# A change to a kernel

A Trainium2 kernel in raw Bass. Each change is traced through the code before it is run; then its result is given, and at the end why.

## The inputs

The reference program's inputs, by name, type and shape:

~~~text
L0_attn_x: float32 [2, 1024, 128]
L0_attn_Wq: float32 [128, 128]
L0_attn_bq: float32 [128]
L0_attn_Wk: float32 [128, 128]
L0_attn_bk: float32 [128]
L0_attn_Wv: float32 [128, 128]
L0_attn_bv: float32 [128]
L0_attn_Wp: float32 [128, 128]
L0_attn_bp: float32 [128]
L0_attn_rel_bias_table: float32 [32, 16]
L0_ffn_Wr: float32 [128, 8]
L0_ffn_norm_w: float32 [8, 128]
L0_ffn_Wg: float32 [8, 128, 256]
L0_ffn_Wu: float32 [8, 128, 256]
L0_ffn_Wd: float32 [8, 256, 128]
L0_ffn_f_norm: float32 [128]
L0_ffn_fWg: float32 [128, 64]
L0_ffn_fWu: float32 [128, 64]
L0_ffn_fWd: float32 [64, 128]
~~~

## The kernel

This version passes the check below. Parts that the changes do not touch are left out, as marked.

~~~python
from contextlib import ExitStack
import concourse.bass as bass
from concourse import mybir
F32 = mybir.dt.float32
BF16 = mybir.dt.bfloat16
U32 = mybir.dt.uint32
I32 = mybir.dt.int32
ALU = mybir.AluOpType
ACT = mybir.ActivationFunctionType
AX = mybir.AxisListType
P = 128
B, T, C = 2, 1024, 128
H, D = 16, 8
TPB = T // P
TT = B * TPB
HG = 4
NG = B * H // HG
CH = 4
NCH = TT // CH
CW = CH * P
NB = 32
NV = 3 * P
QK_ROWS = 9 * D
M_ROW = QK_ROWS
VW = 32
E_NUM, FF, F4, CAP = 8, 256, 64, 512
STACK_IN = 6 * 16
WARM_FIRST, WARM_STACK = 8, 8
NBUF = 3
PBUF = 4
ROW = C + 4
SCALE = float(D) ** -0.5
LN_EPS, RMS_EPS = 1e-5, 1e-6
FAR = 1.0e6
BIG = 3.0e38
UNITS = [(0, 0), (0, 1), (0, 2), (0, 3), (1, 0), (1, 4), (1, 1), (1, 5), (1, 2), (1, 6), (1, 3), (1, 7)]
NU = len(UNITS)
SUNITS = [(0, (0, 1, 2, 3))] + [(t, hs) for t in (1, 2, 3) for hs in ((0, 1), (2, 3))] \
    + [(t, (g,)) for t in (4, 5, 6, 7) for g in range(HG)]
AV_LAG = 3
AV_AT = [0, 3, 1, 0, 4, 4, 3, 2, 3, 4, 3, 2]
Y_AT = (10, 4)
S_AT = [0, 0, 2, 3, 5, 7, 12, 13, 18, 21, 24, 25, 28, 30, 32, 34, 38, 40, 41, 44, 46, 48, 50]
M_AT = 58
def first_col(qb, kt):
    return max(0, kt - CH * qb) * P
def near(qb, kt):
    lo, hi = max(kt, CH * qb), min(kt + 2, CH * qb + CH)
    return (lo - CH * qb) * P, (hi - CH * qb) * P, (lo - kt) * P
NEAR = [n for n, u in enumerate(UNITS) if near(*u)[0] < near(*u)[1]]
NN = len(NEAR)
def s_offset(t, k):
    return k * (t + 1) * P if t < 2 else k * 512
SPANS = [(0, TPB), (TPB, TT)]
SPAN_ENDS = {end // CH - 1: i for i, (_, end) in enumerate(SPANS)}
SPAN_STARTS = {first: i for i, (first, _) in enumerate(SPANS)}
TOKENS_AT = {0: [("A", 0), ("A", 1)], 1: [("B", 0), ("B", 1)], 5: [("C", 0), ("C", 1)], 6: [("D", 0)],
             9: [("A", 2), ("X", 0), ("E", 0)], 10: [("NEAR", 10)], 11: [("NEAR", 11), ("B", 2)]}
LAST_NEAR = [10, 11]
TOKENS_LAST = [("A", 3), ("B", 3), ("F", 0), ("F", 1), ("C", 2), ("C", 3), ("D", 1), ("X", 1), ("E", 1),
               ("F", 2), ("F", 3), ("G", 0), ("G", 1), ("G", 2), ("G", 3)]
def exp_plan(last):
    out = []
    for u in range(NU):
        back = -1 if u < AV_LAG else 0
        tile = (u - AV_LAG) % NU
        items = [("ST", u, g) for g in range(HG)]
        av = [("AV", tile, back)]
        if tile == NU - 1 or tile == CH - 1:
            av.append(("EVAC", 1 if tile == NU - 1 else 0, back))
        items[AV_AT[u]:AV_AT[u]] = av
        if u == Y_AT[1]:
            items.append(("Y", 1, -1))
        if u == Y_AT[0] - 2 * last:
            items.append(("Y", 0, 0))
        out += items
    return out
def plan(prev, do_s, do_t, last):
    out = []
    for n, item in enumerate(exp_plan(last) + [None]):
        if do_s:
            out += [("S", su) for su in range(len(SUNITS)) if S_AT[su] == n]
            if n == M_AT:
                out.append(("M",))
        if item and do_t and (prev or item[0] == "ST" or item[-1] == 0):
            out.append(item)
        if last and item and item[0] == "ST" and item[2] == HG - 1:
            out += TOKENS_AT.get(item[1], [])
    if last:
        out += [("AV", t, 0) for t in range(NU - AV_LAG, NU)] + [("EVAC", 1, 0), ("Y", 1, 0)]
    return out
def positive(v):
    return not isinstance(v, int) or v > 0
def layer_kernel(nc, x, Wq, bq, Wk, bk, Wv, bv, Wp, bp, table, Wr, norm_w, Wg, Wu, Wd, f_norm,
                 fWg, fWu, fWd, c_wide, c_onehot, c_mask, c_rows, c_ones, out):
    ctx = ExitStack()
    with ctx:
        def sb(name, shape, dt=F32):
            return ctx.enter_context(nc.sbuf_tensor(name, shape, dt))
        def sem(name):
            return ctx.enter_context(nc.semaphore(name))
        q_parts = nc.dram_tensor("q_parts", [NG, 3, D, HG * T], BF16, kind="Internal")
        k_parts = nc.dram_tensor("k_parts", [NG, 3, D, HG * T], BF16, kind="Internal")
        g_vec = nc.dram_tensor("g_vec", [H, P, NV], F32, kind="Internal")
        r_vec = nc.dram_tensor("r_vec", [H, P, NV], BF16, kind="Internal")
        slots = nc.dram_tensor("slots", [E_NUM * CAP, ROW], F32, kind="Internal")
        ps_slot = ctx.enter_context(nc.psum_tensor("ps_slot", [P, 2, 1024], F32))
        ps_st = ctx.enter_context(nc.psum_tensor("ps_st", [P, 3, 512], F32))
        ps_av = ctx.enter_context(nc.psum_tensor("ps_av", [P, 512], F32))
        wide = sb("wide", [P, 2 * T + 4 * P + E_NUM + TT])
        cos_t, sin_t = wide[:, 0:T], wide[:, T:2 * T]
        ident = wide[:, 2 * T:2 * T + P]
        below = wide[:, 2 * T + P:2 * T + 2 * P]
        swap = wide[:, 2 * T + 2 * P:2 * T + 4 * P]
        expert_no = wide[:, 2 * T + 4 * P:2 * T + 4 * P + E_NUM]
        token_no = wide[:, 2 * T + 4 * P + E_NUM:2 * T + 4 * P + E_NUM + TT]
        onehot = sb("onehot", [NB, 2 * NV])
        vmask = sb("vmask", [H, 2, NV])
        tab = sb("tab", [NB, H])
        ident_b = sb("ident_b", [P, P], BF16)
        below_b = sb("below_b", [P, P], BF16)
        ones_b = sb("ones_b", [P, P], BF16)
        x_sb = sb("x_sb", [P, TT, C])
        w_attn = sb("w_attn", [P, 8, C])
        bcol = sb("bcol", [P, 2])
        bcol_perm = sb("bcol_perm", [P, 4])
        bv_row = sb("bv_row", [P, C])
        bp_row = sb("bp_row", [P, C])
        stats = sb("stats", [P, TT, 6])
        mv = sb("mv", [P, TT, 2])
# ... lines 131 to 136 left out
        f_all = sb("f_all", [P, H * 2 * P])
        b_all = sb("b_all", [P, H * 2 * P], BF16)
# ... lines 139 to 157 left out
        g_sb = y_raw[0:H, 0, 0:NV]
        r_sb = y_raw[0:H, 1, 0:NV // 2].bitcast(BF16)
# ... lines 160 to 166 left out
        def stack_floats(st, buf, n):
            return st[:, buf, :, :].rearrange("p g t -> p (g t)").bitcast(F32).rearrange("p (e f) -> p e f", e=n)
        wg_all, wu_all = stack_floats(q_stack, 2, E_NUM), stack_floats(k_stack, 2, E_NUM)
        wd_all = stack_floats(k_stack, 0, 2 * E_NUM)
        def col(i, n=1):
            return small[:, i * TT:(i + n) * TT].rearrange("p (t k) -> p t k", k=n)
# ... lines 173 to 200 left out
        const_b = sem("const_b")
# ... lines 202 to 217 left out
        v_ps = sem("v_ps")
        v_done = sem("v_done")
        bswap_ps = sem("bswap_ps")
        bswap_sb = sem("bswap_sb")
        vec_ps = sem("vec_ps")
        vec_exp = sem("vec_exp")
        vec_done = sem("vec_done")
        vec_out = sem("vec_out")
        toep_in = sem("toep_in")
        xb_done = sem("xb_done")
        stack_in = [sem(f"stack_in{i}") for i in range(NBUF)]
        factors_in = [sem(f"factors_in{i}") for i in range(NBUF)]
        slot_full = sem("slot_full")
        slot_used = sem("slot_used")
        scores = sem("scores")
        exp_done = sem("exp_done")
        near_done = sem("near_done")
        last_near_done = sem("last_near_done")
        av_done = sem("av_done")
# ... lines 237 to 241 left out
        mrows_in = sem("mrows_in")
# ... lines 243 to 282 left out
        block = ctx.enter_context(nc.Block())
        def step_args(i):
            return [(2 + 3 * i + j, (2 + j) % NBUF, i + (2 + j) // NBUF) for j in range(3)]
        def slot_base(s):
            if isinstance(s, int) and s < 2:
                return 24 * s
            return 26 * s - 3
        def base_parity(s):
            return slot_base(s) % 2 if isinstance(s, int) else 1
        def load_tiles(eng, dst, vec):
            src = bass.AP(tensor=vec, offset=P - 1, ap=[[NV - 1, P], [P * NV, H], [1, 2 * P]])
            eng.dma_start(dst[:, :].rearrange("p (h c) -> p h c", h=H), src).then_inc(toep_in, 16)
        def load_group(eng, dst, src, n, buf, sems):
            w = HG * 2 * P
            eng.dma_start(dst[:, buf, :, :].rearrange("p g c -> p (g c)"),
                          src[:, bass.ds((n % (H // HG)) * w, w)]).then_inc(sems[buf], 16)
        @block.sync
        def _(sp):
            for c in range(NCH):
                sp.dma_start(x_sb[:, c * CH:(c + 1) * CH, :], x_tiles[:, c * CH:(c + 1) * CH, :]).then_inc(x_in[c], 16)
# ... lines 303 to 305 left out
            def store_parts(c):
                for i, dst in enumerate((q_parts, k_parts)):
                    sp.wait_ge(part_lo, 2 * c + i + 1)
                    for a in range(3):
                        n0, tok = (c // 2) * 4, (c % 2) * CW
                        ap = bass.AP(tensor=dst, offset=(n0 * 3 + a) * HG * D * T + tok,
                                     ap=[[3 * HG * D * T, 4], [T, HG * D], [1, CW]])
                        sp.dma_start(ap, part_f[i][c % 2][:, a, :]).then_inc(parts_out[i][c % 2], 16)
            sp.dma_start(bp_row[:, :], bass.AP(tensor=bp.tensor, offset=0, ap=[[0, P], [1, C]])).then_inc(late_in, 16)
            sp.dma_start(e_norm[:, :], norm_w.rearrange("e h -> h e"), allow_slow_non_contiguous=True).then_inc(late_in, 16)
            sp.dma_start(router[:, :], Wr[:, :]).then_inc(late_in, 16)
            sp.dma_start(fn_col[:, :], f_norm.rearrange("(p a) -> p a", a=1)).then_inc(late_in, 16)
            sp.dma_start(fw[:, 0:F4], fWg[:, :]).then_inc(fw_in, 16)
            sp.dma_start(fw[:, F4:2 * F4], fWu[:, :]).then_inc(fw_in, 16)
            sp.dma_start(fw[0:F4, 2 * F4:2 * F4 + C], fWd[:, :]).then_inc(fw_in, 16)
            def store_vector(dst, vec):
                src = bass.AP(tensor=vec.tensor, offset=vec.offset, ap=[list(vec.ap[0]), [0, P], [1, NV]])
                sp.dma_start(dst[:, :, :], src).then_inc(vec_out, 16)
            sp.wait_ge(vec_done, 2)
            store_vector(r_vec, r_sb)
            sp.wait_ge(zeroed, 2)
            sp.dma_start(k_stack[M_ROW:M_ROW + 3, :, :, :].rearrange("p a b c -> p (a b c)").bitcast(F32),
                         c_ones[0:3, :]).then_inc(ones_in, 16)
            sp.wait_ge(vec_out, 16)
            load_tiles(sp, b_all, r_vec)
            store_parts(0)
            store_parts(1)
            def load_stack(n, buf):
                for a in range(3):
                    sp.dma_start(q_stack[24 * a:24 * a + 24, buf, :, :].rearrange("p g t -> p (g t)"),
                                 bass.AP(tensor=q_parts, offset=n * (3 * HG * D * T) + a * (HG * D * T),
                                         ap=[[0, 3], [HG * T, D], [1, HG * T]])).then_inc(stack_in[buf], 16)
                sp.dma_start(k_stack[0:QK_ROWS, buf, :, :].rearrange("p g t -> p (g t)"),
                             bass.AP(tensor=k_parts, offset=n * (3 * HG * D * T),
                                     ap=[[0, 3], [HG * T, 3 * D], [1, HG * T]])).then_inc(stack_in[buf], 16)
                sp.dma_start(q_stack[M_ROW:M_ROW + 3, buf, :, :].rearrange("p g t -> p (g t)").bitcast(F32),
                             c_ones[3:6, 0:HG * T // 2]).then_inc(stack_in[buf], 16)
                load_group(sp, b_grp, b_all, n, buf, stack_in)
            for i in range(2):
                for j in range(2):
                    sp.wait_ge(parts_out[i][j], 1 * 48)
            sp.wait_ge(toep_in, 16)
            load_stack(0, 0)
            store_vector(g_vec, g_sb)
            load_stack(1, 1)
            store_parts(2)
            store_parts(3)
            for e in range(E_NUM):
                sp.dma_start(slots[e * CAP:(e + 1) * CAP, :], c_rows[:, :]).then_inc(init_out, 16)
            sp.dma_start(out[B * T:B * T + CAP, :], c_rows[:, 0:C]).then_inc(trash_out, 16)
            for i in range(2):
                for j in range(2):
                    sp.wait_ge(parts_out[i][j], 2 * 48)
            def step(s, buf, fill, more=True):
                if more:
                    if positive(48 * (s - 1)):
                        sp.wait_ge(near_done, NN * (s - 1))
                        sp.sem_inc(stack_free, 1)
                    load_stack((s + 1) % NG, (buf + 1) % NBUF)
                    load_group(sp, f_grp, f_all, s + 1, (buf + 1) % NBUF, factors_in)
                sp.wait_ge(mrows_sb, s + 1)
                sp.dma_start(q_stack[M_ROW:M_ROW + 3, buf, :, :].rearrange("a g (t p) -> a (g t) p", p=P),
                             max_rows[:, :]).then_inc(mrows_in, 16)
            step(0, 0, 0, more=False)
            sp.wait_ge(toep_in, 32)
            step(1, 1, 0)
            for s in range(2, NG):
                step(s, s % NBUF, s // NBUF, more=(s + 1 < NG))
            sp.wait_ge(near_done, NN * (NG - 1))
            for dst, src in ((wg_all, Wg), (wu_all, Wu)):
                sp.dma_start(dst, src.rearrange("e h f -> h e f")).then_inc(ew_in, 16)
            sp.dma_start(wd_all, Wd.rearrange("e (c p) h -> p (e c) h", p=P)).then_inc(ew_in, 16)
            def load_slots(e, i):
                src = slots[bass.ds(e * CAP, CAP), :].rearrange("(p j) c -> p j c", j=4)
                sp.dma_start(slot_in[i], src).then_inc(es_in[i], 16)
            sp.wait_ge(dispatched, 2 * TT * 16)
            load_slots(0, 0)
# ... lines 383 to 385 left out
            def more_slots(e, i):
                sp.wait_ge(ewt_done, 2 * (e - 1))
                sp.sem_inc(slots_free, 1)
                load_slots(e, i)
# ... lines 390 to 393 left out
        def _(pool):
            pool.memset(ones_b[:, :], 1.0).then_inc(const_b, 1)
            flat = [st[:, :, :, :].rearrange("p a b c -> p (a b c)").bitcast(F32) for st in (q_stack, k_stack)]
            pool.memset(flat[0], 0.0).then_inc(zeroed, 1)
            pool.wait_ge(w_in, 64)
            for i in range(2):
                src = w_attn[:, i, :].rearrange("p (n g d) -> p n d g", g=HG, d=D)
                plain = w_attn[:, 4 + i, :].rearrange("p (n d g) -> p n d g", g=HG, d=D)
                other = w_attn[:, 6 + i, :].rearrange("p (n d g) -> p n d g", g=HG, d=D)
                pool.tensor_copy(plain, src).then_inc(swapped, 1)
                for a in range(2):
                    d0, d1 = a * D // 2, (1 - a) * D // 2
                    pool.tensor_copy(other[:, :, d0:d0 + D // 2, :], src[:, :, d1:d1 + D // 2, :]).then_inc(swapped, 1)
            pool.memset(flat[1], 0.0).then_inc(zeroed, 1)
            pool.memset(v_grp[:, :, :, :, :], 0.0).then_inc(zeroed, 1)
# ... lines 409 to 424 left out
            def step(s, buf, fill, last=False):
                fbuf = (buf - 1) % NBUF
                pool.wait_ge(factors_in[fbuf], 16 * (fill + 1))
                for r, u in enumerate(NEAR):
                    if last and u in LAST_NEAR:
                        continue
                    qb, kt = UNITS[u]
                    lo, hi, fo = near(qb, kt)
                    pr = probs[:, u % PBUF, :, lo:hi]
                    pool.wait_ge(exp_done, 48 * (s - 1) + HG * (u + 1))
                    if fo == 0:
                        diag = probs[:, u % PBUF, :, lo:lo + P]
                        pool.sem_inc(tile_seen, 1)
                        pool.affine_select(out=diag, in_=diag, compare_op=ALU.is_ge, fill=0.0, base=0,
                                           pattern=[[0, HG], [1, P]], channel_multiplier=-1).then_inc(masked, 1)
                        pool.wait_ge(masked, TPB * (s - 1) + kt + 1)
                    pool.tensor_tensor(pr, pr, f_grp[:, fbuf, :, fo:fo + hi - lo], ALU.mult).then_inc(near_done, 1)
# ... lines 442 to 456 left out
            def add_rows(e, i):
                pool.wait_ge(eo_done, 5 * (e + 1))
                if positive(e):
                    pool.wait_ge(added, 64 * e)
                    pool.sem_inc(add_turn, 1)
                for j in range(4):
                    pool.indirect_dma_start(out[:, :], bass.IndirectOffsetOnAxis(ap=e_tok[:, i, j:j + 1], axis=0),
                                            e_out[i][:, j, :], None, bounds_check=B * T + CAP - 1,
                                            oob_is_err=True, compute_op=ALU.add).then_inc(added, 16)
# ... lines 466 to 472 left out
        def _(act):
            act.dma_start(wide[:, 2 * T:], c_wide[:, 2 * T:]).then_inc(c_in, 16)
            act.dma_start(bcol[:, 0:1], bq.rearrange("(p a) -> p a", a=1)).then_inc(c_in, 16)
            act.dma_start(bcol[:, 1:2], bk.rearrange("(p a) -> p a", a=1)).then_inc(c_in, 16)
            act.dma_start(onehot[:, :], c_onehot[:, :]).then_inc(t_in, 16)
            act.dma_start(tab[:, :], table[:, :]).then_inc(t_in, 16)
            act.dma_start(vmask[:, :, :], c_mask[:, :, :]).then_inc(t_in, 16)
            act.dma_start(wide[:, 0:2 * T], c_wide[:, 0:2 * T]).then_inc(rope_in, 16)
            act.dma_start(bv_row[:, :], bass.AP(tensor=bv.tensor, offset=0, ap=[[0, P], [1, C]])).then_inc(rope_in, 16)
            def copy_xnT(c):
                act.wait_ge(xnT_ps, c + 1)
                if c >= 2:
                    act.wait_ge(v_ps, c - 1)
                act.activation(xnT[c % 2], ps_av[:, :], ACT.Copy).then_inc(xnT_sb, 1)
            act.wait_ge(vec_ps, 2)
            act.activation(g_sb, ps_st[0:H, 1, 0:NV], ACT.Exp, scale=SCALE).then_inc(vec_exp, 1)
            copy_xnT(0)
            for c in range(NCH):
                for i in range(2):
                    act.wait_ge(rope_done, 2 * c + i + 1)
                    if c >= 2:
                        act.wait_ge(parts_out[i][c % 2], 48 * (c // 2))
                    act.activation(part_f[i][c % 2][:, 0, :], qk_f[i], ACT.Copy).then_inc(part_hi, 1)
                    if i == 0 and c + 1 < NCH:
                        copy_xnT(c + 1)
                for i in range(2):
                    act.wait_ge(rest_done, 2 * c + i + 1)
                    act.activation(part_f[i][c % 2][:, 1, :], qk_rest[i], ACT.Copy).then_inc(part_mid, 1)
            def copy_v(n, buf):
                act.activation(v_grp[:, buf, :, :, 0:D],
                               v_all[:, bass.ds(n, 1), :].rearrange("p a (t g d) -> p (a t) g d", g=HG, d=D),
                               ACT.Copy).then_inc(v_copied, 1)
            def token_exp(b):
                act.wait_ge(ex_ready, b + 1)
                part = col(16, 9)[:, SPANS[b][0]:SPANS[b][1], :]
                act.activation(part, part, ACT.Exp).then_inc(ex_done, 1)
            def step(s, buf, fill, prev=True, do_s=True, last=False):
                for what in plan(prev, do_s, True, last):
                    if what[0] == "X":
                        token_exp(what[1])
                    if what[0] == "M":
                        copy_v(s, buf)
                    if what[0] == "ST":
                        u, g = what[1:]
                        qb, kt = UNITS[u]
                        c0 = first_col(qb, kt)
                        if g == 0 and (u >= PBUF or positive(NU * (s - 1))):
                            act.wait_ge(av_done, NU * (s - 1) + u - PBUF + 1)
                        n = HG * u + g
                        act.wait_ge(scores, 48 * (s - 1) + n + 1)
                        act.activation(probs[:, u % PBUF, g, c0:512], ps_st[:, n % 3, c0:512], ACT.Exp,
                                       scale=SCALE).then_inc(exp_done, 1)
                    if what[0] == "EVAC":
                        qb, back = what[1:]
                        act.wait_ge(av_done, NU * (s + back) - (NU - 4 if qb == 0 else 0))
                        old = 2 * (s + back - 1) + (1 if qb else -1)
                        if positive(old):
                            act.wait_ge(y_rcp_done, old)
                        act.activation(y_raw[:, qb, :], ps_av[:, :], ACT.Copy).then_inc(y_evac, 1)
            act.wait_ge(vec_out, 32)
            load_tiles(act, f_all, g_vec)
            act.wait_ge(toep_in, 32)
            load_group(act, f_grp, f_all, 0, 0, factors_in)
            load_group(act, f_grp, f_all, 1, 1, factors_in)
            act.wait_ge(part_lo, 2 * NCH)
            for i in range(2):
                for j in range(2):
                    act.wait_ge(parts_out[i][j], 48 * NCH // 2)
            act.wait_ge(vec_out, 32)
            act.wait_ge(v_done, NCH)
            act.wait_ge(fixed, 1)
# ... lines 544 to 549 left out
            for kind, c in TOKENS_LAST:
                if kind == "X":
                    token_exp(c)
                elif kind == "F":
                    act.wait_ge(fgu_ps, c + 1)
                    if c >= 2:
                        act.wait_ge(f_act_done, c - 1)
                    act.activation(tmp_g[0:F4, c % 2, :], ps_st[0:F4, 2 * (c % 2), :], ACT.Gelu).then_inc(f_gelu, 1)
            def turned(e, i):
                act.wait_ge(eT_ps, e + 1)
                if positive(e - 1):
                    act.wait_ge(gu_ps, 2 * (e - 1))
                act.activation(slotT[i], ps_slot[:, 0, i * 512:(i + 1) * 512], ACT.Copy).then_inc(eT_sb, 1)
            def gelu(e, i):
                for c in range(2):
                    act.wait_ge(gu_ps, 2 * e + c + 1)
                    if positive(2 * e + c - 1):
                        act.wait_ge(e_gated, 2 * e + c - 1)
                    act.activation(tmp_g[:, c, :], ps_st[:, c, :], ACT.Gelu).then_inc(e_gelu, 1)
            act.wait_ge(f_act_done, NCH)
            for e in range(2):
                turned(e, e)
                gelu(e, e)
            with act.Fori(1, E_NUM // 2) as k:
                for i in range(2):
                    turned(2 * k + i, i)
                    gelu(2 * k + i, i)
        @block.tensor
        def _(pe):
            def keep_warm(n):
                some = wide[:, 2 * T:2 * T + 2 * P].bitcast(BF16)
                with pe.Fori(0, n):
                    pe.matmul(ps_av[:, :], ones_b[:, :], some, start=True, stop=True)
            pe.wait_ge(c_in, 48)
            pe.wait_ge(const_b, 3)
            keep_warm(WARM_FIRST)
            pe.wait_ge(t_in, 48)
            for v in range(2):
                pe.matmul(ps_st[0:H, 1 + v, 0:NV], tab[:, :], onehot[:, v * NV:(v + 1) * NV],
                          start=True, stop=True).then_inc(vec_ps, 1)
            pe.wait_ge(c_in, 48)
            for i in range(2):
                mm = pe.matmul(ps_st[:, 0, 2 * i:2 * i + 2], swap[:, i * P:(i + 1) * P], bcol[:, :], start=True, stop=True)
            mm.then_inc(bswap_ps, 1)
            pe.wait_ge(swapped, 6)
            pe.wait_ge(bswap_sb, 1)
            def turn_xn(c):
                pe.wait_ge(xn_done, CH * (c + 1))
                if c >= 1:
                    pe.wait_ge(xnT_sb, c)
                for t in range(CH):
                    mm = pe.transpose(ps_av[:, t * P:(t + 1) * P], xn[c % 2][:, t, :], ident)
                mm.then_inc(xnT_ps, 1)
            turn_xn(0)
            for c in range(NCH):
# ... lines 605 to 615 left out
                for t in range(CH):
                    mm = pe.matmul(ps_st[:, 0, t * P:(t + 1) * P], xnT[c % 2][:, t * P:(t + 1) * P], w_attn[:, 2, :],
                                   start=True, stop=True)
                mm.then_inc(v_ps, 1)
            def s_unit(s, buf, k, slot, su):
                t, heads = SUNITS[su]
                w = (t + 1) * P
                if positive(k - 1):
                    pe.wait_ge(slot_used, k - 1)
                for j, g in enumerate(heads):
                    o = s_offset(t, j)
                    b0 = max(0, (t - 1) * P)
                    for lo in range(0, w, 512):
                        hi = min(w, lo + 512)
                        nlo, nhi = max(lo, b0), hi
                        pe.matmul(ps_slot[:, slot, o + lo:o + hi], q_stack[:, buf, g, t * P:(t + 1) * P],
                                  k_stack[:, buf, g, lo:hi], start=True, stop=(nlo >= nhi))
                        if nlo < nhi:
                            f0 = nlo - (t - 1) * P
                            mm = pe.matmul(ps_slot[:, slot, o + nlo:o + nhi], ident_b[:, :],
                                           b_grp[:, buf, g, f0:f0 + nhi - nlo], start=False, stop=True)
                mm.then_inc(slot_full, 1)
            unit_at = {}
            def token_unit(what, k, slot):
                kind, c = what
                unit_at[what] = k
                pe.wait_ge(slot_used, k - 1)
                if kind == "A":
                    if c >= 2:
                        pe.wait_ge(slot_used, unit_at["Y", c % 2] + 1)
                    for t in range(CH):
                        mm = pe.transpose(ps_slot[:, slot, t * P:(t + 1) * P],
                                          y_all[:, c * CH + t, :, :].rearrange("p a c -> p (a c)"), ident)
                elif kind == "B":
                    pe.wait_ge(slot_used, unit_at["A", c] + 1)
                    for t in range(CH):
# ... lines 652 to 664 left out
                else:
# ... lines 666 to 670 left out
                    for t in range(1, end):
                        lo = max(first, t)
                        mm = pe.matmul(ps_slot[:, slot, (lo - first) * E_NUM:w], ones_b[:, :],
                                       sel_b[:, (lo - t) * E_NUM:(end - t) * E_NUM], start=False, stop=(t == end - 1))
                mm.then_inc(slot_full, 1)
            def step(s, buf, fill, prev=True, do_s=True, do_t=True, last=False):
                tbuf = (buf - 1) % NBUF
# ... lines 678 to 681 left out
                for what in plan(prev, do_s, do_t, last):
# ... lines 683 to 694 left out
                    elif what[0] == "AV":
# ... lines 696 to 699 left out
                        n = s - 1 + back
                        if last and back == 0 and u in LAST_NEAR:
                            pe.wait_ge(last_near_done, LAST_NEAR.index(u) + 1)
                        elif u in NEAR:
                            pe.wait_ge(near_done, NN * n + NEAR.index(u) + 1)
                        else:
                            pe.wait_ge(exp_done, 48 * n + HG * (u + 1))
                        if u in (0, 4) and positive(2 * n + (u == 4)):
                            pe.wait_ge(y_evac, 2 * n + (1 if u == 4 else 0))
                        if u == 0:
                            pe.wait_ge(v_copied, n + 1)
                        for g in range(HG):
                            mm = pe.matmul(ps_av[32 * g:32 * g + VW, c0:512], v_grp[:, vb, kt, g, :],
                                           probs[:, u % PBUF, g, c0:512], start=(u in (0, 4)), stop=(u in (3, 11)),
                                           skip_group_check=True)
                        mm.then_inc(av_done, 1)
                    elif what[0] == "S":
                        s_unit(s, buf, k + n_slot, (slot + n_slot) % 2, what[1])
                        n_slot += 1
                    elif what[0] == "Y":
                        qb, back = what[1:]
                        if last and back == 0:
                            unit_at["Y", qb] = k + n_slot
                        pe.wait_ge(y_evac, 2 * (s - 1 + back) + qb + 1)
                        pe.wait_ge(slot_used, k + n_slot - 1)
                        for t in range(CH):
                            mm = pe.transpose(ps_slot[:, (slot + n_slot) % 2, t * P:(t + 1) * P],
                                              y_raw[:, qb, t * P:(t + 1) * P], ident)
                        mm.then_inc(slot_full, 1)
                        n_slot += 1
                    elif what[0] in "ABCDE":
                        token_unit(what, k + n_slot, (slot + n_slot) % 2)
                        n_slot += 1
                    elif what[0] == "M":
                        pe.wait_ge(msplit, 4 * (s + 1))
                        pe.wait_ge(slot_used, k + n_slot - 1)
                        pe.transpose(ps_slot[0:3 * HG * TPB, (slot + n_slot) % 2, 0:P // 2].bitcast(BF16),
                                     max_parts[:, :, :].rearrange("p a n -> p (a n)"), ident_b[:, :]).then_inc(slot_full, 1)
                        n_slot += 1
                return k + n_slot
            pe.wait_ge(rope_half, 4 * NCH)
            pe.wait_ge(v_done, NCH)
            pe.wait_ge(vec_done, 2)
            pe.wait_ge(ones_in, 16)
            pe.wait_ge(xnT_sb, NCH)
            keep_warm(WARM_STACK)
            step(0, 0, 0, prev=False, do_t=False)
            step(1, 1, 0, prev=False)
            with pe.Fori(0, 2) as i:
                for a in step_args(i):
                    step(*a)
            k = step(NG, NG % NBUF, 0, do_s=False, last=True)
            for what in TOKENS_LAST:
                kind, c = what
                if kind == "F":
                    if c == 0:
                        pe.wait_ge(fw_done, 1)
# ... lines 757 to 764 left out
                elif kind == "G":
                    pe.wait_ge(slot_used, k)
                    pe.wait_ge(f_act_done, c + 1)
                    for t in range(CH):
                        tile = c * CH + t
                        mm = pe.matmul(ps_slot[:, tile // 8, (tile % 8) * C:(tile % 8 + 1) * C],
                                       f_act[c][0:F4, t * P:(t + 1) * P], fw[0:F4, 2 * F4:2 * F4 + C],
                                       start=True, stop=True)
                    mm.then_inc(f_ps, 1)
                elif kind != "X":
                    token_unit(what, k, k % 2)
                    k += 1
            def turn(e, i, n):
                pe.wait_ge(es_in[i], 16 * (n + 1))
                if positive(e - 1):
                    pe.wait_ge(eT_sb, e - 1)
                for j in range(4):
                    mm = pe.transpose(ps_slot[:, 0, i * 512 + j * P:i * 512 + (j + 1) * P], slot_in[i][:, j, 0:C], ident)
                mm.then_inc(eT_ps, 1)
            def gate_up(e, i):
                pe.wait_ge(eT_sb, e + 1)
                pe.wait_ge(ew_done, 2 * (e + 1))
                for c in range(2):
                    if positive(2 * e + c - 1):
                        pe.wait_ge(e_gated, 2 * e + c - 1)
                    pe.matmul(ps_st[:, c, :], wgu[i][:, c * P:(c + 1) * P], slotT[i], start=True, stop=True)
                    up = ps_st[:, 2, :] if c == 0 else ps_av[:, :]
                    pe.matmul(up, wgu[i][:, FF + c * P:FF + (c + 1) * P], slotT[i], start=True,
                              stop=True).then_inc(gu_ps, 1)
            def down(e, i):
                pe.wait_ge(e_gated, 2 * (e + 1))
                for j in range(4):
                    for c in range(2):
                        mm = pe.matmul(ps_slot[:, 1, i * 512 + j * C:i * 512 + (j + 1) * C],
                                       gated[i][:, c, j * P:(j + 1) * P],
                                       wd_all[:, bass.ds(2 * e + c, 1), :].rearrange("p a c -> p (a c)"),
                                       start=(c == 0), stop=(c == 1))
                mm.then_inc(eo_ps, 1)
            pe.wait_ge(base_done, TT // 2)
            turn(0, 0, 0)
# ... lines 805 to 812 left out
                turn(2 * k + 3, 1, k + 1)
                down(2 * k + 1, 1)
            gate_up(E_NUM - 1, 1)
            down(E_NUM - 2, 0)
            down(E_NUM - 1, 1)
        @block.vector
        def _(dve):
            dve.wait_ge(c_in, 48)
            dve.tensor_copy(ident_b[:, :], ident).then_inc(const_b, 1)
            dve.tensor_copy(below_b[:, :], below).then_inc(const_b, 1)
            own = [0]
            def after(ins):
                own[0] += 1
                ins.then_inc(in_order, 1)
                dve.wait_ge(in_order, own[0])
            def rsqrt(dst, v, t):
                after(dve.tensor_scalar(dst.bitcast(U32), v.bitcast(U32), 1, None, ALU.logical_shift_right))
                after(dve.tensor_scalar(dst.bitcast(I32), dst.bitcast(I32), -1.0, float(0x5F3759DF), ALU.mult, ALU.add))
                for _ in range(3):
                    after(dve.tensor_tensor(t, dst, dst, ALU.mult))
                    after(dve.scalar_tensor_tensor(out=t, in0=t, scalar=-0.5, in1=v, op0=ALU.mult, op1=ALU.mult))
                    after(dve.scalar_tensor_tensor(out=dst, in0=t, scalar=1.5, in1=dst, op0=ALU.add, op1=ALU.mult))
            stat_count = [0]
            def norm_stats(src, tiles):
                for t in tiles:
                    dve.bn_stats(stats[:, t, :], src[:, t, :]).then_inc(st_done, 1)
                stat_count[0] += len(tiles)
                dve.wait_ge(st_done, stat_count[0])
                for t in tiles:
                    dve.bn_aggr(mv[:, t, :], stats[:, t, :]).then_inc(mv_done, 1)
                dve.wait_ge(mv_done, stat_count[0])
            def first_norm(tiles):
                norm_stats(x_sb, tiles)
                r, n = slice(tiles[0], tiles[-1] + 1), len(tiles)
                after(dve.tensor_scalar(newton[:, 0, 0:n], mv[:, r, 1], LN_EPS, None, ALU.add))
                rsqrt(rstd[:, 0, r], newton[:, 0, 0:n], newton[:, 1, 0:n])
            def normalise(c):
                if c >= 2:
                    dve.wait_ge(xnT_ps, c - 1)
                for t in range(CH):
                    tile = c * CH + t
                    dve.tensor_scalar(xn[c % 2][:, t, :], x_sb[:, tile, :], mv[:, tile, 0:1], rstd[:, 0, tile:tile + 1],
                                      ALU.subtract, ALU.mult).then_inc(xn_done, 1)
# ... lines 856 to 861 left out
            dve.wait_ge(t_in, 48)
            dve.tensor_tensor(g_sb, g_sb, vmask[:, 0, :], ALU.mult).then_inc(vec_done, 1)
            dve.tensor_tensor(r_sb, ps_st[0:H, 2, 0:NV], vmask[:, 1, :], ALU.add).then_inc(vec_done, 1)
            dve.wait_ge(bswap_ps, 1)
            dve.tensor_copy(bcol_perm[:, :], ps_st[:, 0, 0:4]).then_inc(bswap_sb, 1)
            dve.wait_ge(x_in[2], 16)
            dve.wait_ge(x_in[3], 16)
# ... lines 869 to 871 left out
            for c in range(NCH):
# ... lines 873 to 891 left out
                dve.tensor_tensor(dst, ps_st[:, 0, :].rearrange("p (t n c) -> p t n c", t=CH, n=4),
                                  bass.AP(tensor=bv_row, offset=0, ap=[[C, P], [0, CH], [HG * D, 4], [1, HG * D]]),
                                  ALU.add).then_inc(v_done, 1)
            def step(s, buf, fill, prev=True, do_s=True, do_t=True, last=False):
                k, slot = slot_base(s), base_parity(s)
                n_slot, n_max = 0, 0
                for what in plan(prev, do_s, do_t, last):
# ... lines 899 to 940 left out
                    else:
# ... lines 942 to 944 left out
                        dve.wait_ge(slot_full, k + n_slot + 1)
                        dve.reciprocal(y_rcp[:, qb, :, :], src[:, :, :, D]).then_inc(y_rcp_done, 1)
                        dve.wait_ge(y_rcp_done, 2 * n + qb + 1)
                        hg = n % (H // HG)
# ... lines 949 to 955 left out
            def wide_col(a, n):
                return bass.AP(tensor=a.tensor, offset=a.offset, ap=[list(d) for d in a.ap[:-1]] + [[0, n]])
            RATIO, RINV, RMS, W1, W2, KEEP, S1, OVF, IDX1, IDX2, POS1, POS2, O1, O2, SUM = range(15)
            EXPS, ONE1, ONE2, LG = 16, 25, 33, 41
            def token_unit(what, k, slot):
                kind, c = what
                src = ps_slot[:, slot, 0:CW]
                dve.wait_ge(slot_full, k + 1)
                if kind == "A":
                    dve.tensor_copy(yT[c % 2], src).then_inc(slot_used, 1)
                elif kind == "B":
                    x_c = x_sb[:, c * CH:(c + 1) * CH, :]
                    dve.wait_ge(xb_done, 1)
                    dve.tensor_tensor(x_c, src.rearrange("p (t c) -> p t c", t=CH), x_c, ALU.add).then_inc(slot_used, 1)
                    dve.wait_ge(slot_used, k + 1)
                    norm_stats(x_sb, range(c * CH, (c + 1) * CH))
                    if c in SPAN_ENDS:
                        second_norm(*SPANS[SPAN_ENDS[c]])
                elif kind == "C":
                    dve.tensor_copy(uT[:, c * CW:(c + 1) * CW], src).then_inc(slot_used, 1)
                elif kind == "D":
                    choose(c, k, ps_slot[:, slot, 0:(SPANS[c][1] - SPANS[c][0]) * E_NUM])
                else:
                    positions(c, k, ps_slot[:, slot, 0:(SPANS[c][1] - SPANS[c][0]) * E_NUM])
            def second_norm(first, end):
                r, n = slice(first, end), end - first
                v, t = newton[:, 0:2, 0:n], newton[:, 2:4, 0:n]
                dve.tensor_scalar(v[:, 0, :], mv[:, r, 1], LN_EPS, None, ALU.add)
                after(dve.tensor_scalar(v[:, 1, :], mv[:, r, 1], 1.0 + RMS_EPS, LN_EPS * RMS_EPS, ALU.mult, ALU.add))
                rsqrt(rstd[:, :, r], v, t)
                for i in range(first, end):
                    dve.tensor_scalar(u_rows[:, i, 0:C], x_sb[:, i, :], mv[:, i, 0:1], rstd[:, 1, i:i + 1],
                                      ALU.subtract, ALU.mult).then_inc(u_done, 1)
                rinv = small[:, RINV * TT:(RINV + 1) * TT][:, r]
                after(dve.tensor_tensor(t[:, 0, :], rstd[:, 0, r], rstd[:, 1, r], ALU.mult))
                after(dve.tensor_tensor(rinv, t[:, 0, :], v[:, 1, :], ALU.mult))
            def views(b):
                r = slice(*SPANS[b])
                return (lambda i: small[:, i * TT:(i + 1) * TT][:, r],
                        lambda i: small[:, i * TT:(i + 1) * TT][:, r].rearrange("p (t a) -> p t a", a=1),
                        lambda i: col(i, 8)[:, r, :])
# ... lines 997 to 1070 left out
            def arr(i):
                return small[:, i * TT:(i + 1) * TT]
            def arr3(i):
                return small[:, i * TT:(i + 1) * TT].rearrange("p (t a) -> p t a", a=1)
            def fallback_act(c):
                dve.wait_ge(f_gelu, c + 1)
                up = ps_st[0:F4, 1, :] if c % 2 == 0 else ps_av[0:F4, :]
                dve.tensor_tensor(f_act[c][0:F4, :], tmp_g[0:F4, c % 2, :], up, ALU.mult).then_inc(f_act_done, 1)
# ... lines 1079 to 1094 left out
            def fold_norm(e, i):
                if positive(e - 1):
                    dve.wait_ge(gu_ps, 2 * (e - 1))
                for half, src in ((0, wg_all), (1, wu_all)):
                    dve.tensor_scalar(wgu[i][:, half * FF:(half + 1) * FF],
                                      src[:, bass.ds(e, 1), :].rearrange("p a f -> p (a f)"),
                                      e_norm[:, bass.ds(e, 1)], None, ALU.mult).then_inc(ew_done, 1)
            def weights_of_rows(e, i, n):
                dve.wait_ge(es_in[i], 16 * (n + 1))
# ... lines 1104 to 1116 left out
            def gate(e, i):
                for c in range(2):
                    dve.wait_ge(e_gelu, 2 * e + c + 1)
                    up = ps_st[:, 2, :] if c == 0 else ps_av[:, :]
                    dve.tensor_tensor(gated[i][:, c, :], tmp_g[:, c, :], up, ALU.mult).then_inc(e_gated, 1)
            def scale_rows(e, i):
                dve.wait_ge(eo_ps, e + 1)
                if positive(e - 1):
                    dve.wait_ge(added, 64 * (e - 1))
                dve.tensor_copy(e_tok[:, i, :], e_row_tok[:, i, :]).then_inc(eo_done, 1)
                for j in range(4):
                    dve.tensor_scalar(e_out[i][:, j, :], ps_slot[:, 1, i * 512 + j * C:i * 512 + (j + 1) * C], e_wt[:, i, 2, j:j + 1], None,
                                      ALU.mult).then_inc(eo_done, 1)
# ... lines 1130 to 1155 left out
def shape_constants():
    import math
    import numpy as np
    inv = (1.0 / np.float32(10000.0) ** (np.arange(0, D, 2, dtype=np.float32) / np.float32(D))).astype(np.float32)
    ang = np.arange(T, dtype=np.float32)[None, :] * inv[:, None]
    d_of = (np.arange(P) % (HG * D)) // HG
    ang = ang[d_of % (D // 2)]
    sign = np.where(d_of < D // 2, -1.0, 1.0)[:, None]
    k, m = np.arange(P)[:, None], np.arange(P)[None, :]
    head = m // (HG * D) * HG + m % HG
    d_m = (m % (HG * D)) // HG
    plain, swap = k == head * D + d_m, k == head * D + (d_m + D // 2) % D
    wide = np.concatenate([np.cos(ang), np.sin(ang) * sign, k == m, k < m, plain, swap,
                           np.broadcast_to(np.arange(E_NUM), (P, E_NUM)),
                           np.arange(TT)[None, :] * P + k], axis=1).astype(np.float32)
    def bucket(n):
        big = 16 + int(math.log(max(n, 1) / 16) / math.log(8) * 16) if n >= 16 else n
        return min(big, NB - 1)
    onehot = np.zeros((NB, 2, NV), np.float32)
    mask = np.zeros((H, 2, NV), np.float32)
    for y in range(NV):
        for v, n in ((0, y - (P - 1)), (1, 2 * P - 1 - y)):
            if n >= 0:
                onehot[bucket(n), v, y] += 1
                onehot[NB - 1, v, y] -= 1
                mask[:, v, y] = 1 - v
            else:
                mask[:, v, y] = -1e30 * v
    rows = np.zeros((CAP, ROW), np.float32)
# ... lines 1185 to 1189 left out
_INS = ["L0_attn_x", "L0_attn_Wq", "L0_attn_bq", "L0_attn_Wk", "L0_attn_bk", "L0_attn_Wv", "L0_attn_bv",
        "L0_attn_Wp", "L0_attn_bp", "L0_attn_rel_bias_table", "L0_ffn_Wr", "L0_ffn_norm_w", "L0_ffn_Wg",
        "L0_ffn_Wu", "L0_ffn_Wd", "L0_ffn_f_norm", "L0_ffn_fWg", "L0_ffn_fWu", "L0_ffn_fWd"]
def kernel(**inputs):
# ... lines 1194 to 1199 left out
    for name, a in [(n, inputs[n]) for n in _INS] + list(shape_constants().items()):
        a = _np.ascontiguousarray(a)
        arrays[f"in_{name}_dram"] = a
        args.append(nc.dram_tensor(f"in_{name}_dram", a.shape, _mybir.dt.from_np(a.dtype), kind="ExternalInput").ap())
    args.append(nc.dram_tensor("out_0_dram", (B * T + CAP, C), _mybir.dt.float32, kind="ExternalOutput").ap())
# ... lines 1205 to 1208 left out
~~~

## The check

Each version is built for the chip and then run in the instruction-level simulator with its race detector on. The run must end, and the outputs must be finite and agree with the reference within bounds. A version can fail by a data race, a semaphore race, a deadlock, NaN or inf, wrong values, a read of memory that it has not written, or a refusal by the build. The simulator fills memory that was never written with NaN and refuses most reads of bytes that still belong to an earlier tile. The race detector takes semaphore waits and drains, with what follows from them, as order. Queue order serves between TensorE's matmuls and transposes, except in the row-tile case below; on another engine it does not order a compute instruction's write after an earlier compute instruction's read, whatever the distance. It also counts as data races, when nothing orders them, two engines on one PSUM bank and 32-partition quadrant, reads included; two matmuls from different row tiles of one tiling mode into one bank and quadrant; and two Pool instructions in which different Q7 cores both read or both write the same 16 partitions, the cores being counted from each operand's start partition. A wait on an engine's compute instruction covers its earlier compute instructions. Most reads of SBUF or PSUM bytes last written under another tensor's name are refused, padding included.

## Change 1, to the kernel above

~~~diff
--- before.py
+++ after.py
@@ -57,6 +57,7 @@
 TOKENS_AT = {0: [("A", 0), ("A", 1)], 1: [("B", 0), ("B", 1)], 5: [("C", 0), ("C", 1)], 6: [("D", 0)],
              9: [("A", 2), ("X", 0), ("E", 0)], 10: [("NEAR", 10)], 11: [("NEAR", 11), ("B", 2)]}
 LAST_NEAR = [10, 11]
+N_FLIP = H * 2 * P // 512
 TOKENS_LAST = [("A", 3), ("B", 3), ("F", 0), ("F", 1), ("C", 2), ("C", 3), ("D", 1), ("X", 1), ("E", 1),
                ("F", 2), ("F", 3), ("G", 0), ("G", 1), ("G", 2), ("G", 3)]
 def exp_plan(last):
@@ -82,6 +83,8 @@
             out += [("S", su) for su in range(len(SUNITS)) if S_AT[su] == n]
             if n == M_AT:
                 out.append(("M",))
+        if n % 6 == 5 and n // 6 < N_FLIP and not do_t:
+            out.append(("FLIP", n // 6))
         if item and do_t and (prev or item[0] == "ST" or item[-1] == 0):
             out.append(item)
         if last and item and item[0] == "ST" and item[2] == HG - 1:
@@ -101,23 +104,25 @@
             return ctx.enter_context(nc.semaphore(name))
         q_parts = nc.dram_tensor("q_parts", [NG, 3, D, HG * T], BF16, kind="Internal")
         k_parts = nc.dram_tensor("k_parts", [NG, 3, D, HG * T], BF16, kind="Internal")
-        g_vec = nc.dram_tensor("g_vec", [H, P, NV], F32, kind="Internal")
-        r_vec = nc.dram_tensor("r_vec", [H, P, NV], BF16, kind="Internal")
+        g_vec = nc.dram_tensor("g_vec", [H, NV], F32, kind="Internal")
+        r_vec = nc.dram_tensor("r_vec", [H, NV], BF16, kind="Internal")
         slots = nc.dram_tensor("slots", [E_NUM * CAP, ROW], F32, kind="Internal")
         ps_slot = ctx.enter_context(nc.psum_tensor("ps_slot", [P, 2, 1024], F32))
         ps_st = ctx.enter_context(nc.psum_tensor("ps_st", [P, 3, 512], F32))
         ps_av = ctx.enter_context(nc.psum_tensor("ps_av", [P, 512], F32))
-        wide = sb("wide", [P, 2 * T + 4 * P + E_NUM + TT])
+        wide = sb("wide", [P, 2 * T + 5 * P + E_NUM + TT])
         cos_t, sin_t = wide[:, 0:T], wide[:, T:2 * T]
         ident = wide[:, 2 * T:2 * T + P]
         below = wide[:, 2 * T + P:2 * T + 2 * P]
         swap = wide[:, 2 * T + 2 * P:2 * T + 4 * P]
-        expert_no = wide[:, 2 * T + 4 * P:2 * T + 4 * P + E_NUM]
-        token_no = wide[:, 2 * T + 4 * P + E_NUM:2 * T + 4 * P + E_NUM + TT]
+        flip = wide[:, 2 * T + 4 * P:2 * T + 5 * P]
+        expert_no = wide[:, 2 * T + 5 * P:2 * T + 5 * P + E_NUM]
+        token_no = wide[:, 2 * T + 5 * P + E_NUM:2 * T + 5 * P + E_NUM + TT]
         onehot = sb("onehot", [NB, 2 * NV])
         vmask = sb("vmask", [H, 2, NV])
         tab = sb("tab", [NB, H])
         ident_b = sb("ident_b", [P, P], BF16)
+        flip_b = sb("flip_b", [P, P], BF16)
         below_b = sb("below_b", [P, P], BF16)
         ones_b = sb("ones_b", [P, P], BF16)
         x_sb = sb("x_sb", [P, TT, C])
@@ -224,6 +229,8 @@
         vec_done = sem("vec_done")
         vec_out = sem("vec_out")
         toep_in = sem("toep_in")
+        flip_ps = sem("flip_ps")
+        flip_sb = sem("flip_sb")
         xb_done = sem("xb_done")
         stack_in = [sem(f"stack_in{i}") for i in range(NBUF)]
         factors_in = [sem(f"factors_in{i}") for i in range(NBUF)]
@@ -289,8 +296,10 @@
             return 26 * s - 3
         def base_parity(s):
             return slot_base(s) % 2 if isinstance(s, int) else 1
+        def flip_bank(j):
+            return ps_st[:, j % 4, :] if j % 4 < 3 else ps_av[:, :]
         def load_tiles(eng, dst, vec):
-            src = bass.AP(tensor=vec, offset=P - 1, ap=[[NV - 1, P], [P * NV, H], [1, 2 * P]])
+            src = bass.AP(tensor=vec, offset=0, ap=[[1, P], [NV, H], [1, 2 * P]])
             eng.dma_start(dst[:, :].rearrange("p (h c) -> p h c", h=H), src).then_inc(toep_in, 16)
         def load_group(eng, dst, src, n, buf, sems):
             w = HG * 2 * P
@@ -318,16 +327,15 @@
             sp.dma_start(fw[:, 0:F4], fWg[:, :]).then_inc(fw_in, 16)
             sp.dma_start(fw[:, F4:2 * F4], fWu[:, :]).then_inc(fw_in, 16)
             sp.dma_start(fw[0:F4, 2 * F4:2 * F4 + C], fWd[:, :]).then_inc(fw_in, 16)
-            def store_vector(dst, vec):
-                src = bass.AP(tensor=vec.tensor, offset=vec.offset, ap=[list(vec.ap[0]), [0, P], [1, NV]])
-                sp.dma_start(dst[:, :, :], src).then_inc(vec_out, 16)
             sp.wait_ge(vec_done, 2)
-            store_vector(r_vec, r_sb)
+            for dst, vec in ((r_vec, r_sb), (g_vec, g_sb)):
+                sp.dma_start(dst[:, :], vec).then_inc(vec_out, 16)
+            sp.wait_ge(vec_out, 32)
+            load_tiles(sp, b_all, r_vec)
+            load_tiles(sp, f_all, g_vec)
             sp.wait_ge(zeroed, 2)
             sp.dma_start(k_stack[M_ROW:M_ROW + 3, :, :, :].rearrange("p a b c -> p (a b c)").bitcast(F32),
                          c_ones[0:3, :]).then_inc(ones_in, 16)
-            sp.wait_ge(vec_out, 16)
-            load_tiles(sp, b_all, r_vec)
             store_parts(0)
             store_parts(1)
             def load_stack(n, buf):
@@ -344,9 +352,8 @@
             for i in range(2):
                 for j in range(2):
                     sp.wait_ge(parts_out[i][j], 1 * 48)
-            sp.wait_ge(toep_in, 16)
+            sp.wait_ge(toep_in, 32)
             load_stack(0, 0)
-            store_vector(g_vec, g_sb)
             load_stack(1, 1)
             store_parts(2)
             store_parts(3)
@@ -367,7 +374,7 @@
                 sp.dma_start(q_stack[M_ROW:M_ROW + 3, buf, :, :].rearrange("a g (t p) -> a (g t) p", p=P),
                              max_rows[:, :]).then_inc(mrows_in, 16)
             step(0, 0, 0, more=False)
-            sp.wait_ge(toep_in, 32)
+            sp.wait_ge(flip_sb, N_FLIP)
             step(1, 1, 0)
             for s in range(2, NG):
                 step(s, s % NBUF, s // NBUF, more=(s + 1 < NG))
@@ -529,9 +536,10 @@
                         if positive(old):
                             act.wait_ge(y_rcp_done, old)
                         act.activation(y_raw[:, qb, :], ps_av[:, :], ACT.Copy).then_inc(y_evac, 1)
-            act.wait_ge(vec_out, 32)
-            load_tiles(act, f_all, g_vec)
-            act.wait_ge(toep_in, 32)
+            for j in range(N_FLIP):
+                act.wait_ge(flip_ps, j + 1)
+                act.activation(f_all[:, j * 512:(j + 1) * 512], flip_bank(j), ACT.Copy).then_inc(flip_sb, 1)
+            act.wait_ge(flip_sb, N_FLIP)
             load_group(act, f_grp, f_all, 0, 0, factors_in)
             load_group(act, f_grp, f_all, 1, 1, factors_in)
             act.wait_ge(part_lo, 2 * NCH)
@@ -581,7 +589,7 @@
                 with pe.Fori(0, n):
                     pe.matmul(ps_av[:, :], ones_b[:, :], some, start=True, stop=True)
             pe.wait_ge(c_in, 48)
-            pe.wait_ge(const_b, 3)
+            pe.wait_ge(const_b, 4)
             keep_warm(WARM_FIRST)
             pe.wait_ge(t_in, 48)
             for v in range(2):
@@ -632,7 +640,7 @@
                                   k_stack[:, buf, g, lo:hi], start=True, stop=(nlo >= nhi))
                         if nlo < nhi:
                             f0 = nlo - (t - 1) * P
-                            mm = pe.matmul(ps_slot[:, slot, o + nlo:o + nhi], ident_b[:, :],
+                            mm = pe.matmul(ps_slot[:, slot, o + nlo:o + nhi], flip_b[:, :],
                                            b_grp[:, buf, g, f0:f0 + nhi - nlo], start=False, stop=True)
                 mm.then_inc(slot_full, 1)
             unit_at = {}
@@ -713,6 +721,11 @@
                                            probs[:, u % PBUF, g, c0:512], start=(u in (0, 4)), stop=(u in (3, 11)),
                                            skip_group_check=True)
                         mm.then_inc(av_done, 1)
+                    elif what[0] == "FLIP":
+                        j = what[1]
+                        if j >= 4:
+                            pe.wait_ge(flip_sb, j - 3)
+                        pe.matmul(flip_bank(j), flip, f_all[:, j * 512:(j + 1) * 512], start=True, stop=True).then_inc(flip_ps, 1)
                     elif what[0] == "S":
                         s_unit(s, buf, k + n_slot, (slot + n_slot) % 2, what[1])
                         n_slot += 1
@@ -740,6 +753,7 @@
             pe.wait_ge(rope_half, 4 * NCH)
             pe.wait_ge(v_done, NCH)
             pe.wait_ge(vec_done, 2)
+            pe.wait_ge(toep_in, 32)
             pe.wait_ge(ones_in, 16)
             pe.wait_ge(xnT_sb, NCH)
             keep_warm(WARM_STACK)
@@ -819,6 +833,7 @@
         def _(dve):
             dve.wait_ge(c_in, 48)
             dve.tensor_copy(ident_b[:, :], ident).then_inc(const_b, 1)
+            dve.tensor_copy(flip_b[:, :], flip).then_inc(const_b, 1)
             dve.tensor_copy(below_b[:, :], below).then_inc(const_b, 1)
             own = [0]
             def after(ins):
@@ -1165,7 +1180,7 @@
     head = m // (HG * D) * HG + m % HG
     d_m = (m % (HG * D)) // HG
     plain, swap = k == head * D + d_m, k == head * D + (d_m + D // 2) % D
-    wide = np.concatenate([np.cos(ang), np.sin(ang) * sign, k == m, k < m, plain, swap,
+    wide = np.concatenate([np.cos(ang), np.sin(ang) * sign, k == m, k < m, plain, swap, k + m == P - 1,
                            np.broadcast_to(np.arange(E_NUM), (P, E_NUM)),
                            np.arange(TT)[None, :] * P + k], axis=1).astype(np.float32)
     def bucket(n):
~~~

### Trace

1. The diff, in order.
 - `N_FLIP = H*2*P//512` = 8. `plan` emits `("FLIP", n // 6)` at n = 5, 11, ..., 47 where `do_t` is false.
 - `g_vec`, `r_vec` shrink to [H, NV]. `wide` grows by P columns for `flip`; `flip_b` is a new bf16 tile. New semaphores: `flip_ps`, `flip_sb`.
 - `flip_bank(j)` cycles through `ps_st` banks 0 to 2 and `ps_av`. `load_tiles` reads with partition step 1.
 - sync queue: both vectors stored, wait `vec_out` 32, both tables loaded; `toep_in` wait 16 becomes 32, and the later `toep_in` 32 becomes `flip_sb` 8.
 - Scalar queue: its table load goes; eight copies from PSUM into `f_all` arrive.
 - Tensor queue: `const_b` 4, `flip_b` in `s_unit`, the FLIP matmul, a `toep_in` 32 wait.
 - Vector queue: a third `const_b` copy. Host: the anti-identity in `wide`.

2. Values. The old source put v[h, P-1-p+c] at (p, h, c), from offset 127 and partition step 383 over rows replicated at pitch 384. The new one puts v[h, p+c] there; the largest index is 127+255 = 382 < 384. `k + m == P - 1` as stationary operand gives out[m] = in[127-m], which is v[127-m+c], the old tile. For `b_grp` the flip happens inside `s_unit`, through `flip_b`. The mask value -1e30 is finite, so its products with 0 are zero. The values agree.

3. Constants. The host order is cos, sin, ident, below, plain, swap, flip, expert, token. The views place `flip` at 2T+4P, `expert_no` at 2T+5P, `token_no` 8 later: a match. The scalar queue's `wide[:, 2 * T:]` load covers `flip`, and `dve.wait_ge(c_in, 48)` precedes the copy. `const_b` collects `ones_b`, `ident_b`, `flip_b`, `below_b`: 4, as awaited. Growth is 512 + 256 bytes per partition; no total can be formed from the printed lines.

4. Are the vectors and tables ready? `vec_done` 2 orders both vectors before their stores. The wait for 32 is the full count of two DMAs, as the Trainium skill's DMA page requires for data to have landed. `toep_in` reaches 32 from the two loads, and every printed wait asks 32. `g_sb` and `r_sb` lie in `y_raw`, first overwritten by EVAC; the scalar queue still has a second `act.wait_ge(vec_out, 32)` before its steps, so that write is ordered. `f_all` is now filled earlier; whether views in lines 139 to 157 overlap it is not printed.

5. FLIP operands. The stationary operand is fp32 [128,128], the moving one fp32 [128,512], and the output one 2 KiB bank: legal. Copy j overwrites the columns that matmul j read, after `flip_ps` j+1. Both `f_grp` loaders wait `flip_sb` 8: `act.wait_ge(flip_sb, N_FLIP)` and the sync queue's before `step(1, 1, 0)`. `f_all` is ordered.

6. Who gets FLIP items? The tensor queue's `step(0, 0, 0, prev=False, do_t=False)` does. The scalar `step` passes True for `do_t`, so it gets none. The vector `step` calls the same `plan`; its dispatch is in lines 899 to 940, left out, so how it skips a FLIP is not visible. `exp_plan` has 48+12+2+2 = 64 items, so n runs 0 to 64, and all eight flips fall at or before 47.

7. Deadlock? Copies need `flip_ps`; the tensor queue reaches j = 4 needing `flip_sb` 1. Step 0 depends on stack loads, whose `part_hi` and `part_mid` increments come from the scalar queue's earlier loop. The sync queue's `flip_sb` wait follows its step 0 row DMA. No cycle appears.

8. PSUM before the flips. Banks 0 to 2 of `ps_st` were read by the vector engine; `rope_half`, `v_done` and `vec_done` are awaited. `ps_av` was read by `copy_xnT`; `xnT_sb` NCH is awaited. Flips 0 to 3 start on drained banks so far as printed lines show.

9. PSUM among the flips. j = 4 waits `flip_sb` 1 (bank 0 read), j = 5 waits 2, j = 6 waits 3, j = 7 waits 4 (`ps_av` read). Each bank is drained before its second use. After j = 7 the tensor queue knows only that copies 0 to 3 are done; copies 4, 5, 6, 7 remain to be ordered with whatever writes those banks next.

10. What writes them next? `ps_av`: the first AV of step 1 waits `near_done` or `exp_done`, both from work after the scalar queue's flips, so copy 7 is covered. `ps_st`: the scalar `step` reads score tile n from `ps_st[:, n % 3, c0:512]`, so score units n = 0, 1, 2 of step 1 write banks 0, 1, 2, which copies 4, 5, 6 read. For n ≥ 3, reuse of a bank must await `exp_done` of unit n-3, which the scalar engine signals after its flips. For n = 0, 1, 2 of the first step there is no earlier exp to await.

11. Does some other wait carry `flip_sb` 5 to 7 to the tensor queue before those three units? The remaining waits of step 0 after j = 7 are `slot_used` and `msplit`; `slot_used` is raised by the vector engine. Step 1 needs q and k stacks for buffers 0 and 1, loaded by the sync queue before any flip wait, and the maximum rows from `mrows_in`. That DMA is issued by `step(0, 0, 0, more=False)`, which waits `mrows_sb` and stands before `sp.wait_ge(flip_sb, N_FLIP)`. The printed scalar `step` takes no part in producing the maxima. The removed `toep_in` wait stood at the same later place, so it gave no cover either.

12. The score code (lines 683 to 694) is left out, but the diff has no hunk inside it, and neither `flip_sb` nor `flip_ps` existed before, so it cannot name them. AV is absent before these units: with `prev=False` the AV items of u = 0 to 2 carry back = -1 and are dropped. Nothing printed orders copies 4 to 6 before score matmuls 0 to 2. In time the maximum rows' DMA round trip probably leaves the copies long finished, but elapsed time is no order for the detector. The pair is a read and a write on one bank and quadrant by two engines, which the PSUM page of the Trainium skill asks to guard by semaphore per bank and quadrant.

13. Weighing: values, counts and the in-place flip hold. The fault met first is the unordered reuse of `ps_st` at the start of step 1: the last lap of flip copies is awaited by both `f_grp` loaders but not by the tensor queue. The unseen vector dispatch and hidden waits are the remaining doubt. The forecast is a data race on PSUM.

Verdict before the run: it fails with a data race (chance of passing: 35 in 100).

### Result

The version failed with a data race.

~~~text
PsumBankConflict: PSUM bank conflict (core 0): PE WRITE(ps_st) and the earlier Activation READ(ps_st) both use PSUM bank 4, partitions 0-31, and nothing orders them: the earlier instruction is Activation instruction #34 and engine PE is only synchronized with Activation instructions through #33.
Prior Instruction I-901 : ACT Activation wait:S[flip_ps]>=5 out=[dt.float32@f_all_set+2048:[[4096, 128], [1, 512]]] in=[dt.float32@ps_st_set:[[1536, 128], [1, 512]], 0, 1, 0] func=ActivationFunctionType.Copy  update:S[flip_sb]++1
Current Instruction I-2237 :  PE Matmult wait:S[mrows_in]>=16 out=[dt.float32@ps_st_set:[[1536, 128], [1, 512]]] in=[dt.bfloat16@q_stack_set:[[12288, 128], [1, 512]], dt.bfloat16@k_stack_set:[[12288, 128], [1, 128]]] start_tensor_calc=True stop_tensor_calc=True tile_size=(128, 128) tile_position=(0, 0)  update:S[scores]++1
~~~

## Trying a fix

Steps 10 to 12 found this. `flip_ps` >= 5 marks copy j = 4, which reads `ps_st` bank 0, PSUM bank 4 after the four of `ps_slot`. The write raising `scores` is step 1's first, and PE knows Activation only through #33; copies 5 and 6 are equally uncovered.

~~~diff
--- before.py
+++ after.py
@@ -759,4 +759,5 @@
             keep_warm(WARM_STACK)
             step(0, 0, 0, prev=False, do_t=False)
+            pe.wait_ge(flip_sb, N_FLIP)
             step(1, 1, 0, prev=False)
             with pe.Fori(0, 2) as i:
~~~

The wait stands after all eight flips and before the first score matmul, so copies 4 to 7 are ordered before any reuse of their banks. It cannot block: those copies need only flips already issued, and the scalar queue runs them before its steps. The count is `N_FLIP`, 8, with one increment per copy. The doubt left is a second fault in left-out lines, such as a view over `f_all` or a later bank user. Chance of passing: 88 in 100.

The patched version passed the check.

The run confirms that the wait closes the race on bank 4 and that no second fault stood behind it in the simulator; the patched version was not run on a chip. It is a cure that keeps the whole change. It gives up a possible overlap: score unit 0 needs `flip_sb` 5, unit 1 needs 6 and unit 2 needs 7, yet all now follow copy 7. No other printed place needs mending.

## Why change 1 failed

The rule comes from the check: two engines on one PSUM bank and quadrant must be ordered, reads included.

The passing kernel had the same score matmuls but no flip copies. Its early scalar read of `ps_st` into `g_sb` comes before the vector engine's work on `g_sb`, and so before `pe.wait_ge(vec_done, 2)`.

On a chip an overlap would be a `PSUM_COLLISION` by the PSUM page, and the row-maximum chain before the score matmul does not order copy 4; whether they would meet is not run.

The trace in hindsight. Steps 9 to 12 decided it, and they hold: `j = 7 waits 4`, the next writer of each bank, and the absence of any other wait carrying copies 4 to 6.

Step 8 is incomplete: it names only the vector engine as reader of the `ps_st` banks, while the scalar queue also read bank 1 into `g_sb`; it does list `vec_done` as awaited. Step 10's claim for n ≥ 3 and step 12's reading of the score code rested on left-out lines; the message shows `mrows_in` as the failing matmul's wait. The vector dispatch of step 6 did not fail first, and the patched version passes without altering it.

To carry over. When a new loop borrows PSUM banks in rotation, follow the last lap: in-loop waits cover only the reuse inside the loop, so the next access to each bank by another engine must be ordered after the final reads, by its own wait or through other waits, as copy 7 is through the exponentials.
